# A change to a kernel

A Trainium2 kernel in raw Bass. Each change is traced through the code before it is run; then its result is given, and at the end why.

## The inputs

The reference program's inputs, by name, type and shape:

~~~text
x: float32 [2500, 256]
src: int32 [40000]
dst: int32 [40000]
edge_attr_64: float32 [40000, 64]
edge_type_8: int32 [40000]
edge_weight: float32 [40000]
L0_gnn_basis: float32 [4, 256, 256]
L0_gnn_comp: float32 [8, 4]
L0_gnn_loop_weight: float32 [256, 256]
L0_gnn_bias_param: float32 [256]
L0_ffn_router_w1: float32 [256, 128]
L0_ffn_router_b1: float32 [128]
L0_ffn_router_w2: float32 [128, 6]
L0_ffn_router_b2: float32 [6]
L0_ffn_expert_w1: float32 [6, 256, 256]
L0_ffn_expert_b1: float32 [6, 256]
L0_ffn_expert_w2: float32 [6, 256, 256]
L0_ffn_expert_b2: float32 [6, 256]
L0_ffn_expert_w3: float32 [6, 256, 256]
L0_ffn_expert_b3: float32 [6, 256]
L1_gnn_Wq: float32 [256, 256]
L1_gnn_bq: float32 [256]
L1_gnn_Wk: float32 [256, 256]
L1_gnn_bk: float32 [256]
L1_gnn_Wv: float32 [256, 256]
L1_gnn_bv: float32 [256]
L1_gnn_We: float32 [64, 32]
L1_gnn_be: float32 [32]
L1_gnn_Wo: float32 [256, 256]
L1_gnn_bo: float32 [256]
L1_gnn_ln1_g: float32 [256]
L1_gnn_ln1_b: float32 [256]
L1_gnn_ln2_g: float32 [256]
L1_gnn_ln2_b: float32 [256]
L1_gnn_W1: float32 [256, 1024]
L1_gnn_b1: float32 [1024]
L1_gnn_W2: float32 [1024, 256]
L1_gnn_b2: float32 [256]
L1_gnn_alpha: float32 [1]
L1_gnn_beta: float32 [1]
L1_ffn_router_w: float32 [8, 256]
L1_ffn_w1: float32 [8, 256, 256]
L1_ffn_b1: float32 [8, 256]
L1_ffn_w2: float32 [8, 256, 256]
L1_ffn_b2: float32 [8, 256]
~~~

## The kernel

This version passes the check below. Parts that the changes do not touch are left out, as marked.

~~~python
from contextlib import ExitStack
import concourse.bass as bass
from concourse import mybir
P = 128
N = 2500
NT = -(-N // P)
NP = NT * P
BT = 4
BLK = BT * P
NB = NP // BLK
D = 256
DK = D // P
# ... lines 13 to 72 left out
def windows(nc, engine, g, i, first=0):
    _, at = nc.values_load_multi_w_load_instructions(
        g.win[0:1, ds(i * G + first, G)], engines=[engine], min_val=0, max_val=NP,
        skip_runtime_bounds_check_because="a window starts at an edge's node, or at NP")
    return at
def ds(a, n):
    return bass.ds(a, n)
# ... lines 80 to 96 left out
def stage_load(nc, d, g):
    with ExitStack() as ctx:
# ... lines 99 to 108 left out
        with nc.Block(no_gpsimd_drain=True) as block:
            @block.sync
            def _(sp):
                sp.dma_start(ahead[:, :], d.line).then_inc(line_loaded, 16)
                for dst, src in ((g.dstI[:, :], d.dst), (g.typI[:, :], d.typ), (g.srcI[:, 0:ET], d.src), (g.ew[:, :], d.ew)):
# ... lines 114 to 150 left out
def stage_sort(nc, d, g):
    RN = 512
    with ExitStack() as ctx:
# ... lines 154 to 167 left out
        place = m.sb("place", [P, 1], I32)
# ... lines 169 to 177 left out
        with nc.Block(no_gpsimd_drain=True) as block:
            @block.gpsimd
            def _(pool):
                with pool.If(pool.value_load(g.flags[0:1, 0:1], min_val=0, max_val=1)):
# ... lines 182 to 184 left out
                    with pool.Fori(0, ET) as t:
                        pool.wait_ge(rec_ready, t + 1)
                        settle(pool)
                        nc.gpsimd.indirect_dma_start(d.sorted[:, :], bass.IndirectOffsetOnAxis(ap=place[:, 0:1], axis=0),
# ... lines 189 to 211 left out
            def _(dve):
                with dve.If(dve.value_load(g.flags[0:1, 0:1], min_val=0, max_val=1)):
# ... lines 214 to 249 left out
                    with dve.Fori(0, ET) as i:
# ... lines 251 to 258 left out
                        nc.vector.tensor_tensor(place[:, :], part[:, 0:1], rank[:, ds(i, 1)], ALU.add)
                        for c, from_ in enumerate((g.srcI, g.dstI, g.typI, g.ew)):
# ... lines 261 to 266 left out
                    with dve.Fori(0, ET) as i:
                        dve.wait_ge(back, i * 16 + 16)
                        for c, to in enumerate((g.srcI, g.dstI, g.typI, g.ew)):
# ... lines 270 to 308 left out
RINGC = 9
# ... lines 310 to 314 left out
B0 = (2,) * 10
# ... lines 316 to 318 left out
NB0 = len(B0)
READY_AFTER = [min((NG // NT + 1) * T0[b + 1], NG - 1) for b in range(NB0)]
# ... lines 321 to 333 left out
def stage_tables(nc, d, g):
    with ExitStack() as ctx:
# ... lines 336 to 380 left out
        place = {chunk: c for c, chunk in enumerate(made)}
# ... lines 382 to 390 left out
        with nc.Block(no_gpsimd_drain=True) as block:
            @block.gpsimd
            def _(pool):
# ... lines 394 to 402 left out
                nc.gpsimd.memset(g.srcI[:, ET:KS + G], 0).then_inc(shapes_ready, 1)
# ... lines 404 to 410 left out
            def _(dve):
# ... lines 412 to 443 left out
                def take(tile, j):
                    c = place[tile, j]
# ... lines 446 to 537 left out
                nc.vector.scalar_tensor_tensor(out=g.idx0[:, 0:ET], in0=g.srcI[:, 0:ET], scalar=float(NREL), in1=g.typI[:, :],
# ... lines 539 to 573 left out
                with dve.If(over):
                    with dve.Fori(0, XS) as k:
# ... lines 576 to 578 left out
                        nc.vector.tensor_copy(g.srcI[:, ds(k + ET, 1)], g.srcI[:, ds(tl, 1)]).then_inc(moved, 1)
                    dve.wait_ge(moved, XS)
            @block.scalar
            def _(act):
# ... lines 583 to 588 left out
                def take(tile, j):
                    c = place[tile, j]
# ... lines 591 to 619 left out
            def _(pe):
# ... lines 621 to 625 left out
                def chunk(tile, j):
# ... lines 627 to 629 left out
                    c = place[tile, j]
# ... lines 631 to 695 left out
def index_copies(nc, act, g, ixs, got, copied, i, slots=range(G)):
    for b in slots:
        act.wait_ge(got[b], i * 16 + 16)
        settle(act)
        nc.scalar.copy(ixs[:, b:b + 1], g.srcI[:, ds(i * G + (G + b), 1)]).then_inc(copied, 1)
def first_indices(nc, g, ixs, copied):
    for b in range(G):
        nc.scalar.copy(ixs[:, b:b + 1], g.srcI[:, b:b + 1]).then_inc(copied, 1)
def gathers(nc, pool, g, ring, ixs, table, got, copied, free, per, i):
    for b in range(G):
# ... lines 706 to 708 left out
        nc.gpsimd.indirect_dma_start(ring[:, b, :], None, table[:, :],
                                     bass.IndirectOffsetOnAxis(ap=ixs[:, b:b + 1], axis=0)).then_inc(got[b], 16)
# ... lines 711 to 717 left out
def stage_all_windows0(nc, d, g):
    with ExitStack() as ctx:
# ... lines 720 to 728 left out
        with nc.Block(no_gpsimd_drain=True) as block:
# ... lines 730 to 739 left out
            def _(pool):
                nc.gpsimd.memset(zero[:, :], 0.0).then_inc(zero_ready, 1)
                pool.wait_ge(zeroed, 32)
                with pool.Fori(0, KS) as i:
                    pool.wait_ge(copied, i + 1)
                    settle(pool)
                    nc.gpsimd.indirect_dma_start(hg[:, :], None, d.h[:, :],
                                                 bass.IndirectOffsetOnAxis(ap=ixs[:, 0:1], axis=0)).then_inc(got, 16)
# ... lines 748 to 776 left out
        t.mark(nc.vector.tensor_reduce(out, r.p[:, :, 0:n], AX.X, op))
        t.wait(dve)
    def spread(v):
        return v.unsqueeze(2).to_broadcast([P, bt, n])
    if bias is None:
        t.mark(nc.vector.tensor_copy(r.p[:, :, :], psL))
    else:
        t.mark(nc.vector.tensor_tensor(r.p[:, :, :], psL, bias.unsqueeze(1).to_broadcast([P, bt, n]), ALU.add))
    t.wait(dve)
    red(r.m[:, :, 0], ALU.max)
    nc.vector.tensor_tensor(r.p[:, :, :], r.p[:, :, :], spread(r.m[:, :, 0]), ALU.subtract).then_inc(r.shifted, 1)
    dve.wait_ge(r.p_ready, last * i + 1)
    red(r.m[:, :, 0], ALU.add)
    t.mark(nc.vector.reciprocal(r.m[:, :, 1], r.m[:, :, 0]))
    t.wait(dve)
    t.mark(nc.vector.tensor_tensor(r.p[:, :, :], r.p[:, :, :], spread(r.m[:, :, 1]), ALU.mult))
    t.wait(dve)
    for j in range(2):
        red(r.m[:, :, j], ALU.max)
        t.mark(nc.vector.tensor_tensor(r.k[:, j, :, :], r.p[:, :, :], spread(r.m[:, :, j]), ALU.is_equal))
        t.wait(dve)
        t.mark(nc.vector.tensor_tensor(r.k[:, j, :, :], r.k[:, j, :, :], g.rev[:, 0:n].unsqueeze(1).to_broadcast([P, bt, n]), ALU.mult))
        t.wait(dve)
        t.mark(nc.vector.tensor_reduce(r.m[:, :, 2], r.k[:, j, :, :], AX.X, ALU.max))
        t.wait(dve)
        t.mark(nc.vector.tensor_tensor(r.k[:, j, :, :], r.k[:, j, :, :], spread(r.m[:, :, 2]), ALU.is_equal))
        t.wait(dve)
        if j == 0:
            t.mark(nc.vector.scalar_tensor_tensor(out=r.p[:, :, :], in0=r.k[:, 0, :, :], scalar=-2.0, in1=r.p[:, :, :],
                                                  op0=ALU.mult, op1=ALU.add))
            t.wait(dve)
def mix_dve(nc, dve, r, t, n, g1, g2, done, bt=BT):
    def spread(v):
        return v.unsqueeze(2).to_broadcast([P, bt, n])
    nc.vector.tensor_tensor(r.k[:, 0, :, :], r.k[:, 0, :, :], spread(g1), ALU.mult)
    t.mark(nc.vector.tensor_tensor(r.k[:, 1, :, :], r.k[:, 1, :, :], spread(g2), ALU.mult))
    t.wait(dve)
    nc.vector.tensor_tensor(r.gate[:, :, :], r.k[:, 0, :, :], r.k[:, 1, :, :], ALU.add).then_inc(done, 1)
def vec(g, name, k=0):
    c = COL[name][0] + k
    return g.cols[:, c:c + 1]
def row(g, name):
    return g.rows[:, ROW[name][0]:ROW[name][1]]
BEGIN0 = (8.50, 18.21, 26.73, 38.53, 45.39, 52.68, 59.85, 67.35, 74.08, 80.63)
PACE0 = (12.94, 10.92, 15.34, 11.02, 11.48, 10.69, 10.69, 10.36, 10.73, 11.53)
GROUP0 = {
    "PE": (("group", 0.127),),
    "DVE": (("halves", 0.124), ("prepare", 0.781),),
    "ACT": (("odd", -0.018),),
    "SP": (("store", 2.347),),
}
BLOCK0 = {
    "PE": (("turn", 0, 0.199), ("hidden", 0, 0.252), ("A", 0, 0.281), ("logits", 0, 0.297), ("A", 1, 0.304), ("B", 0, 0.338),
           ("A", 2, 0.364), ("gateT", 0, 0.365), ("B", 1, 0.372), ("A", 3, 0.382), ("bias", 0, 0.435), ("C", 0, 0.464), ("C", 1, 0.489),
           ("B", 2, 0.497), ("A", 4, 0.569), ("B", 3, 0.622), ("C", 2, 0.646), ("A", 5, 0.679), ("C", 3, 0.703), ("B", 4, 0.735),
           ("B", 5, 0.753), ("C", 4, 0.829), ("q", 2, 0.864), ("C", 5, 0.900), ("turn2", 0, 1.255), ("q", 3, 1.298), ("q", 0, 1.306),
           ("q", 1, 1.351)),
    "DVE": (("norm", 0, -0.000), ("normed", 0, 0.078), ("gates", 0, 0.303), ("C", 0, 0.509), ("C", 1, 0.583), ("C", 2, 0.654),
           ("C", 3, 0.797), ("C", 4, 0.847), ("C", 5, 0.897), ("addx", 0, 1.023), ("post", 0, 1.030), ("post1", 0, 1.066),
           ("post2", 0, 1.142), ("q", 0, 1.286), ("q", 1, 1.286), ("rest", 0, 1.341), ("q", 3, 1.344), ("low", 0, 1.492),
           ("biases", 0, 1.528), ("q", 2, 1.605)),
    "ACT": (("std", 0, 0.017), ("turn", 0, 0.211), ("hidden", 0, 0.239), ("A", 0, 0.281), ("gates", 0, 0.288), ("A", 1, 0.304),
           ("gateT", 0, 0.309), ("B", 0, 0.338), ("A", 2, 0.364), ("B", 1, 0.372), ("A", 3, 0.382), ("bias", 0, 0.424), ("B", 2, 0.497),
           ("A", 4, 0.569), ("B", 3, 0.622), ("A", 5, 0.679), ("B", 4, 0.735), ("B", 5, 0.753), ("std1", 0, 1.042), ("std2", 0, 1.095),
           ("turn2", 0, 1.287), ("high", 0, 1.327), ("mid", 0, 1.377)),
    "SP": (("kv", 0, 1.675), ("q3", 0, 1.684), ("xu", 0, 2.404)),
}
def order0(groups, engine):
    out = []
    for b in range(NB0):
        out += [(BEGIN0[b] + PACE0[b] * place, what, b, e) for what, e, place in BLOCK0[engine] if what != "q" or e < B0[b]]
    for i in range(groups):
        out += [(i + place, what, i, 0) for what, place in GROUP0[engine]]
    out.sort(key=lambda piece: piece[0])
    return [piece[1:] for piece in out]
def stage_sums_experts(nc, d, g, redo):
    with ExitStack() as ctx:
        p = "re0" if redo else "ex0"
        m = Mem(nc, ctx, p)
        if not redo:
            hg = m.sb("hg", [P, RING0, D])
            oh = m.sb("oh", [P, 3, TP, WG])
            part = m.sb("part", [WG, SUMS, D])
            odd = m.sb("odd", [WG, 2, D])
            qrow = m.sb("qrow", [P, WQ])
            dT16 = m.sb("dT16", [P, 3, P], BF16)
            rep = m.sb("rep", [P, 2, SG, H])
            dT = m.sb("dT", [P, 2, P])
            mk = m.sb("mk", [P, 4, MK], BF16)
            db = m.sb("db", [WQ, 2, TP * P], BF16)
            ohT = m.sb("ohT", [WQ, 2, TP * P], BF16)
            boB = m.sb("boB", [P, DK, P])
            ne = m.sb("ne", [P, 2, P])
        stat = m.sb("stat", [P, BT0, 6])
        mv = m.sb("mv", [P, BT0, 2])
        std = m.sb("std", [P, BT0])
        rstd = m.sb("rstd", [P, BT0])
        stat2 = m.sb("stat2", [P, BT0, 6])
        mv2 = m.sb("mv2", [P, BT0, 2])
        std2 = m.sb("std2", [P, BT0])
        rstd2 = m.sb("rstd2", [P, BT0])
        r = Names()
        r.p, r.m, r.k, r.gate, r.gateT = (m.sb("r_p", [P, BT0, E0]), m.sb("r_m", [P, BT0, 4]), m.sb("r_k", [P, 2, BT0, E0]),
                                          m.sb("gate", [P, BT0, E0]), m.sb("gateT", [E0, BLK0]))
        r.shifted, r.p_ready = m.cleared_sem("shifted"), m.cleared_sem("p_ready")
        xn = m.sb("xn", [P, BT0, D])
        xn2 = m.sb("xn2", [P, BT0, D])
        xT = m.sb("xT", [P, DK, BLK0])
        x2T = m.sb("x2T", [P, DK, BLK0])
        rhT = m.sb("rhT", [P, BLK0])
        h1 = m.sb("h1", [P, 2, DK, BLK0])
        h2 = m.sb("h2", [P, 2, DK, BLK0])
        acc = m.sb("acc", [P, BT0, D])
        qkv = m.sb("qkv", [P, BT0, 3 * D])
        q3 = m.sb("q3", [P, BT0, 3, D], BF16)
        rest = xn2
        psG = m.ps("psG", [P, 512])
        psW = m.ps("psW", [P, 2, 512])
        psH = m.ps("psH", [P, 3, 512])
        psC = m.ps("psC", [P, 2 * BT0, D])
        psD, psM = (psC[:, 2 * j:2 * j + 2, :].rearrange("p a c -> p (a c)") for j in range(2))
        turns = psW[:, 0, :].rearrange("p (k c) -> p k c", k=DK)
        mixed = psW[:, 0, :].rearrange("p (t c) -> p t c", t=BT0)
        got = [] if redo else [m.cleared_sem(f"got{b}") for b in range(RING0)]
        oh_stored, db_got, ohT_stored, mk_stored = ([] if redo else [m.cleared_sem(f"{name}{j}") for j in range(n)]
                                                    for name, n in (("oh_stored", 3), ("db_got", 2), ("ohT_stored", 2), ("mk_stored", 4)))
        names = ("oh_ready", "summed", "odd_ready", "part_ready", "stored", "joined", "filled", "qrow_ready", "grp_turned", "grp_ready", "grp_stored", "rep_ready",
                 "rep_turned", "dT_ready", "ne_ready", "cut_ready", "ohT_ready", "boB_ready", "bo_made", "ab_ready",
                 "biased", "xu_stored", "x_loaded", "sums_loaded",
                 "norm_chain", "gate_chain", "post_chain", "var_ready", "std_ready", "var2_ready", "std2_ready", "xn_ready", "xn2_ready",
                 "turned", "turned2", "xT_ready", "x2T_ready", "hidden", "rhT_ready", "logits", "gate_ready", "gate_turned", "gateT_ready",
                 "bias_mixed", "acc_ready", "acc_free", "half_made", "half_ready", "c_ready", "c_used", "qkv_made", "qkv_ready",
                 "high_ready", "rest_ready", "mid_ready", "q3_ready", "kv_stored", "q3_stored", "later")
        s = Names()
        (s.oh_ready, s.summed, s.odd_ready, s.part_ready, s.stored, s.joined, s.filled, s.qrow_ready, s.grp_turned, s.grp_ready, s.grp_stored, s.rep_ready,
         s.rep_turned, s.dT_ready, s.ne_ready, s.cut_ready, s.ohT_ready, s.boB_ready, s.bo_made, s.ab_ready,
         s.biased, s.xu_stored, s.x_loaded, s.sums_loaded,
         s.norm_chain, s.gate_chain, s.post_chain, s.var_ready, s.std_ready, s.var2_ready, s.std2_ready, s.xn_ready, s.xn2_ready,
# ... lines 915 to 918 left out
        LAST = NB0 - 1
# ... lines 920 to 928 left out
        orders = {engine: order0(0 if redo else NG, engine) for engine in ("PE", "DVE", "ACT", "SP")}
        half = {}
        for what, b, e in orders["PE"]:
            if what in ("A", "B"):
                half[what, b, e] = len(half)
        assert [v for v in orders["PE"] if v[0] in ("A", "B")] == [v for v in orders["ACT"] if v[0] in ("A", "B")]
        before, last = {}, None
        for what, b, e in orders["PE"]:
# ... lines 937 to 947 left out
        with nc.Block(no_gpsimd_drain=True) as block:
            @block.gpsimd
            def _(pool):
                if not redo:
# ... lines 952 to 962 left out
                    for t in range(TE):
                        if t >= RING0 and t % TP == 0:
                            pool.wait_ge(s.summed, (t - RING0) // TP + 1)
                        nc.gpsimd.indirect_dma_start(hg[:, t % RING0, :], None, d.h[:, :],
                                                     bass.IndirectOffsetOnAxis(ap=g.idx0[:, t:t + 1], axis=0)).then_inc(got[t % RING0], 16)
# ... lines 968 to 973 left out
            def _(dve):
# ... lines 975 to 1038 left out
                def norm(b):
                    t = Tally(s.norm_chain, b, 3)
                    dve.wait_ge(s.sums_loaded, 16 * (NB0 if redo else b + 1))
                    if redo:
                        dve.wait_ge(s.x_loaded, 16 * NB0)
# ... lines 1044 to 1123 left out
                def program(_):
                    if not redo:
# ... lines 1126 to 1132 left out
                        nc.vector.memset(mk[:, :, :], -FAR).then_inc(s.filled, 1)
# ... lines 1134 to 1140 left out
                        dve.wait_ge(s.filled, 1)
                        dve.wait_ge(s.ab_ready, 1)
                    for what, b, e in orders["DVE"]:
# ... lines 1144 to 1165 left out
                        if what == "biases":
# ... lines 1167 to 1234 left out
            def _(pe):
# ... lines 1236 to 1319 left out
                def program(_):
# ... lines 1321 to 1330 left out
                    for what, b, e in orders["PE"]:
# ... lines 1332 to 1368 left out
            def _(sp):
# ... lines 1370 to 1397 left out
                def program(_):
                    if redo:
                        for b in range(NB0):
# ... lines 1401 to 1403 left out
                        sp.wait_ge(s.sums_loaded, 16 * NB0)
# ... lines 1405 to 1413 left out
                    for what, b, e in orders["SP"]:
# ... lines 1415 to 1438 left out
                        if what == "kv":
# ... lines 1440 to 1442 left out
                            sp.dma_start(d.kv[rows_of(b), :].rearrange("(t p) c -> p t c", p=P), qkv[:, 0:B0[b], D:3 * D]).then_inc(s.kv_stored, 16)
                        if what == "xu":
# ... lines 1445 to 1453 left out
                    sp.wait_ge(s.kv_stored, 16 * NB0)
                    sp.wait_ge(s.q3_stored, 16 * NB0)
                    sp.wait_ge(s.xu_stored, 32 * NB0)
# ... lines 1457 to 1470 left out
SLOT1 = {
    "PE": (("sums", -0.271), ("feat", -0.236), ("cols", -0.027), ("turnS", 0.247), ("carry", 0.444), ("turnR", 0.580), ("ends", 0.830), ("ques", 0.900)),
    "DVE": (("carry", -0.498), ("add", -0.280), ("sub", -0.216), ("rows", -0.102), ("halves", 0.049), ("weigh", 0.145), ("max0", 0.160), ("scan", 0.184), ("max1", 0.229), ("mul", 0.311), ("back", 0.449), ("red", 0.629)),
    "ACT": (("odd", -0.123), ("exp", 0.044), ("pw", 0.245), ("feat", 0.502), ("scale", 1.507)),
    "SP": (("loadE", -0.087), ("loadQ", 0.100), ("store", 0.737), ("masks", 0.950)),
}
BLOCK1 = {
    "PE": (("att", 0, -0.093), ("wo", 0, 0.425), ("turnN", 0, 1.334), ("f", 0, 2.377), ("f", 1, 2.442), ("f", 2, 2.513), ("y", 0, 2.976),
# ... lines 1479 to 1483 left out
    "DVE": (("att", 0, -0.202), ("wo", 0, 0.407), ("norm", 0, 5.512), ("logits", 0, 6.502), ("mix", 0, 6.996), ("C", 0, 7.608),
# ... lines 1485 to 1490 left out
    "SP": (("out", 0, 14.900),),
# ... lines 1492 to 1494 left out
def order1(slots, engine):
    out = []
    for b in range(NC):
        at = start1(b, slots)
        if engine == "SP":
            out.append((at - 1, "load", b, min(max(at - 1 - LAG, 0), NG)))
        out += [(at + place, what, b, e) for what, e, place in BLOCK1[engine]]
    for i in range(slots):
        out += [(i + place, what, i, 0) for what, place in SLOT1[engine]]
    out.sort(key=lambda piece: piece[0])
    return [piece[1:] for piece in out]
def stage_attention(nc, d, g, redo):
    with ExitStack() as ctx:
        m = Mem(nc, ctx, "rea" if redo else "att")
        if not redo:
            kv = m.sb("kv", [P, RINGC * TP, 2 * D + H])
# ... lines 1511 to 1521 left out
            ends = m.sb("ends", [1, 2, H + P])
# ... lines 1523 to 1555 left out
        kv_got = [] if redo else [m.cleared_sem(f"kv_got{b}") for b in range(RINGC)]
        in_got = [m.cleared_sem(f"in_got{b}") for b in range(INS)]
        eft_got = [m.cleared_sem(f"eft_got{b}") for b in range(INS)]
        oh_got = [m.cleared_sem(f"oh_got{b}") for b in range(3)]
        mk_got = [m.cleared_sem(f"mk_got{b}") for b in range(2)]
        blk_got = [m.cleared_sem(f"blk_got{b}") for b in range(2)]
        names = ("filled", "q_ready", "ep_made", "ep_ready", "added", "product", "reduced", "s_ready", "turned", "scanned", "m_ready",
                 "ends_turned", "rows_chain", "rows_ready", "cols_made", "cols_ready", "first_in", "r_ready", "r_turned", "d_ready", "p_ready",
                 "fac_in", "fac_ready", "pw_ready", "pv_ready", "carried", "crow_ready", "summed", "odd_ready", "part_ready", "stored", "joined",
                 "den_chain", "att_ready", "att_turned", "aT_ready", "a_made", "u_ready", "norm_chain", "var_ready", "std_ready", "xn_ready",
                 "turned2", "xT_ready", "h_made", "h_ready", "y_made", "y_used", "x_ready", "norm3_chain", "var3_ready", "std3_ready", "xn3_ready",
                 "turned3", "x3T_ready", "logits", "gate_chain", "gate_ready", "gate_turned", "gateT_ready", "bias_mixed", "acc_ready",
                 "a1_made", "h1_ready", "c_ready", "c_used", "out_ready", "out_stored")
        s = Names()
        (s.filled, s.q_ready, s.ep_made, s.ep_ready, s.added, s.product, s.reduced, s.s_ready, s.turned, s.scanned, s.m_ready,
         s.ends_turned, s.rows_chain, s.rows_ready, s.cols_made, s.cols_ready, s.first_in, s.r_ready, s.r_turned, s.d_ready, s.p_ready,
         s.fac_in, s.fac_ready, s.pw_ready, s.pv_ready, s.carried, s.crow_ready, s.summed, s.odd_ready, s.part_ready, s.stored, s.joined,
         s.den_chain, s.att_ready, s.att_turned, s.aT_ready, s.a_made, s.u_ready, s.norm_chain, s.var_ready, s.std_ready, s.xn_ready,
         s.turned2, s.xT_ready, s.h_made, s.h_ready, s.y_made, s.y_used, s.x_ready, s.norm3_chain, s.var3_ready, s.std3_ready, s.xn3_ready,
         s.turned3, s.x3T_ready, s.logits, s.gate_chain, s.gate_ready, s.gate_turned, s.gateT_ready, s.bias_mixed, s.acc_ready,
         s.a1_made, s.h1_ready, s.c_ready, s.c_used, s.out_ready, s.out_stored) = (m.cleared_sem(n) for n in names)
        psF, psL = psT[0:1, 0:P], psT[0:1, P:2 * P]
        psCol, psCarry = psT[:, P:P + 2], psT[0:1, P + 4:P + 4 + H * VW]
        orders = {engine: order1(0 if redo else SLOTS, engine) for engine in SLOT1}
        assert redo or all(e > DONE_AFTER[b] for what, b, e in orders["SP"] if what == "load")
        bank, before, last = {}, {}, {}
        used_at, held, when = [-3, -2, -1], set(), 0
        for what, b, e in orders["PE"]:
            for unit in {"att": ("turnA",), "wo": ("wo",), "turnN": ("turnN",), "f": ("f",), "turnX": ("turnX",), "A": ("A",),
                         "logits": ("logits",), "mix": ("gateT", "bias"), "C": ("C",), "y": ("y",)}.get(what, ()):
                when += 1
                if unit == "y" and e > 0:
                    if e == FK - 1:
                        held.clear()
                        used_at[bank["y", b, 0]] = when
                    continue
                n = min((n for n in range(3) if n not in held), key=lambda n: used_at[n])
                if unit == "y":
                    held.add(n)
                used_at[n] = when
                bank[unit, b, e] = n
                before[unit, b, e] = last.get(n)
                last[n] = (unit, b, e)
        def drained(unit, b, e):
            return {"turnA": (s.aT_ready, b + 1), "wo": (s.u_ready, b + 1), "turnN": (s.xT_ready, b + 1), "f": (s.h_ready, b * FK + e + 1),
                    "y": (s.y_used, b + 1), "turnX": (s.x3T_ready, b + 1), "A": (s.h1_ready, 2 * (b * E1 + e) + 2),
                    "logits": (s.gate_chain, b * 21 + 1), "gateT": (s.gateT_ready, b + 1), "bias": (s.acc_ready, b + 1),
                    "C": (s.c_used, BC * (b * E1 + e) + BC)}[unit]
        def used(b):
            return CB - (NP - N if b == NC - 1 else 0)
        def tiles(i):
            return range(i * TP, min((i + 1) * TP, TE))
        def joins(j):
            return j - -(-j // SGG)
        def softmax(i, step):
            n = i // SGG - 1
            return n if i % SGG == step and 0 <= n < NSG else None
        with nc.Block(no_gpsimd_drain=True) as block:
            @block.gpsimd
            def _(pool):
                if not redo:
                    def join(j):
                        if j % SGG == 0:
                            return
                        at = pool.value_load(g.win[0:1, j * TP:j * TP + 1], min_val=0, max_val=NP)
                        pool.wait_ge(s.part_ready, j + 1)
                        pool.wait_ge(s.stored, 16 * j)
                        if joins(j):
                            pool.wait_ge(s.joined, 16 * joins(j))
                        nc.gpsimd.dma_start(d.o[ds(at, 1), :], part[0:1, j % 3, :], accum_op=ALU.add).then_inc(s.joined, 16)
                    for t in range(TE):
                        i = t // TP
                        if i >= RINGC and t % TP == 0:
                            pool.wait_ge(s.summed, i - RINGC + 1)
                        elif i >= 3 and t % TP == 0:
                            pool.wait_ge(s.added, i - 2)
                        nc.gpsimd.indirect_dma_start(kv[:, t % (RINGC * TP), H:H + 2 * D], None, d.kv[:, :],
                                                     bass.IndirectOffsetOnAxis(ap=g.srcI[:, t:t + 1], axis=0)).then_inc(kv_got[i % RINGC], 16)
                        if i >= RINGC and t % TP == 0:
                            join(i - RINGC)
                    for j in range(NG - RINGC, NG):
                        join(j)
                    pool.wait_ge(s.joined, 16 * joins(NG))
            @block.vector
            def _(dve):
                def heads(i):
                    return S[:, i // SGG % 2, i % SGG * TP:(i % SGG + 1) * TP, :]
                def keys(i):
                    return kv[:, i % RINGC * TP:i % RINGC * TP + TP, H:H + D]
                def add(i):
                    dve.wait_ge(kv_got[i % RINGC], 64 * (i // RINGC) + 16 * len(tiles(i)))
                    dve.wait_ge(s.ep_ready, i + 1)
                    k = keys(i).rearrange("p t (a c) -> p t a c", c=DH)
                    nc.vector.tensor_tensor(k, k, epb[:, i % 2, :, :].unsqueeze(2).to_broadcast([P, TP, H, DH]), ALU.add).then_inc(s.added, 1)
                def multiply(i):
                    dve.wait_ge(s.added, i + 1)
                    dve.wait_ge(s.q_ready, i + 1)
                    nc.vector.tensor_tensor(keys(i), keys(i), psQ[:, :, :], ALU.mult).then_inc(s.product, 1)
                def reduce(i):
                    dve.wait_ge(s.product, i + 1)
                    if i // SGG >= 2:
                        dve.wait_ge(s.d_ready, i // SGG - 1)
                    nc.vector.tensor_reduce(heads(i), keys(i).rearrange("p t (a c) -> p t a c", c=DH), AX.X, ALU.add).then_inc(s.reduced, 1)
                def scan(n):
                    dve.wait_ge(s.turned, n + 1)
                    dve.wait_ge(mk_got[n % 2], 16 * (n // 2 + 1))
                    if n >= 1:
                        dve.wait_ge(s.r_ready, n)
                    nc.vector.tensor_tensor_scan(fwd[:, :], mk[:, n % 2, 0:P], psT[:, 0:P], -FAR, ALU.add, ALU.max).then_inc(s.scanned, 1)
                def scan_back(n):
                    dve.wait_ge(s.scanned, n + 1)
                    nc.vector.tensor_tensor_scan(M[:, ::-1], mk[:, n % 2, P:0:-1], fwd[:, ::-1], -FAR, ALU.add, ALU.max).then_inc(s.m_ready, 1)
                def rows(n):
                    t = Tally(s.rows_chain, n, 3)
                    dve.wait_ge(s.ends_turned, n + 1)
                    if n == 0:
                        dve.wait_ge(s.filled, 1)
                    else:
                        dve.wait_ge(s.cols_made, n)
                        nc.vector.tensor_copy(ends[:, n % 2, 0:H], ends[:, (n + 1) % 2, P:P + H])
                    t.mark(nc.vector.tensor_copy(ends[:, n % 2, H:H + P], psL))
                    t.mark(nc.vector.tensor_tensor(fs[:, 0:P - H].rearrange("p (t a) -> p t a", a=H), psF[:, H:P].rearrange("p (t a) -> p t a", a=H),
                                                   g.cont[0:1, n * SG + 1:(n + 1) * SG].unsqueeze(2).to_broadcast([1, SG - 1, H]), ALU.add))
                    t.wait(dve)
                    t.mark(nc.vector.tensor_tensor(lc[:, :, :], ends[:, n % 2, 0:P].rearrange("p (t a) -> p t a", a=H),
                                                   g.cont[0:1, n * SG:(n + 1) * SG].unsqueeze(2).to_broadcast([1, SG, H]), ALU.add))
                    nc.vector.tensor_tensor(lnew[:, :], ends[:, n % 2, H:H + P], fs[:, :], ALU.max)
                    t.wait(dve)
                    nc.vector.tensor_tensor(fnew[:, :], psF, lc[:, :, :].rearrange("p t a -> p (t a)"), ALU.max).then_inc(s.rows_ready, 1)
                    t.close()
                def factor(n):
                    dve.wait_ge(s.rows_ready, n + 1)
                    if n >= 2:
                        dve.wait_ge(s.crow_ready, n - 2)
                    nc.vector.tensor_tensor(fac[:, n % 2, :], lc[:, 0, :], fnew[:, 0:H], ALU.subtract).then_inc(s.fac_in, 1)
                def columns(n):
                    dve.wait_ge(s.cols_made, n + 1)
                    nc.vector.tensor_copy(col[:, :], psCol).then_inc(s.cols_ready, 1)
                def maximum(n, part_of):
                    if part_of == 0:
                        dve.wait_ge(s.cols_ready, n + 1)
                        if n >= 1:
                            dve.wait_ge(s.r_turned, n)
                        nc.vector.scalar_tensor_tensor(out=R[:, :], in0=mk[:, n % 2, HEAD:HEAD + P], scalar=col[:, 0:1], in1=M[:, :],
                                                       op0=ALU.add, op1=ALU.max).then_inc(s.first_in, 1)
# ... lines 1701 to 1719 left out
                def weigh(i):
                    n = i // SGG
                    dve.wait_ge(s.p_ready, n + 1)
                    b = i % RINGC * TP
                    nc.vector.tensor_tensor(kv[:, b:b + TP, 0:H * VW].rearrange("p t (a c) -> p t a c", c=VW)[:, :, :, 0:DH],
                                            kv[:, b:b + TP, H + D:H + 2 * D].rearrange("p t (a c) -> p t a c", c=DH),
# ... lines 1726 to 1823 left out
                def program(_):
                    if not redo:
                        nc.vector.memset(ends[:, :, :], -FAR)
                        nc.vector.memset(fs[:, :], -FAR)
                        nc.vector.memset(S[:, :, :, :], 0.0).then_inc(s.filled, 1)
                        dve.wait_ge(s.filled, 1)
                    for what, b, e in orders["DVE"]:
# ... lines 1831 to 1897 left out
            def _(act):
                def features(i):
                    act.wait_ge(s.ep_made, i + 1)
                    if i >= 2:
                        act.wait_ge(s.added, i - 1)
                    nc.scalar.copy(epb[:, i % 2, :, :].rearrange("p (a t) c -> p t a c", a=2),
                                   psE[:, 0:P].rearrange("p (t a c) -> p t a c", a=2, c=DH)).then_inc(s.ep_ready, 1)
# ... lines 1905 to 1913 left out
                def program(_):
                    if not redo:
                        features(0)
                    for what, b, e in orders["ACT"]:
# ... lines 1918 to 1924 left out
                        if what == "pw":
                            i, j = b, b - LAG
                            if 0 <= j + 1 < NG:
                                n = j + 1
                                b = n % RINGC * TP
                                act.wait_ge(s.p_ready, n // SGG + 1)
                                nc.scalar.copy(kv[:, b:b + TP, 0:H * VW].rearrange("p t (a c) -> p t a c", c=VW)[:, :, :, DH],
# ... lines 1932 to 1943 left out
                        if what == "feat":
                            i, j = b, b - LAG
                            if i + 1 < NG:
                                features(i + 1)
# ... lines 1948 to 1958 left out
                        if what == "f":
                            act.wait_ge(s.h_made, b * FK + e + 1)
                            nc.scalar.activation(h[:, e % 4, 0:used(b)], psR[:, bank["f", b, e], 0:used(b)], ACT.Gelu, bias=vec(g, "gb1", e)).then_inc(s.h_ready, 1)
                        if what == "norm":
                            root(std3, mv3, s.var3_ready, s.std3_ready, b)
                        if what == "turnX":
                            act.wait_ge(s.turned3, b + 1)
                            nc.scalar.copy(t3[:, :, :].rearrange("p k c -> p (k c)"), psR[:, bank["turnX", b, 0], :]).then_inc(s.x3T_ready, 1)
                        if what == "A":
                            n = b * E1 + e
                            act.wait_ge(s.a1_made, n + 1)
                            for k in range(DK):
                                nc.scalar.activation(h1[:, n % 3, k, 0:used(b)], psR[:, bank["A", b, e], k * CB:k * CB + used(b)], ACT.Gelu,
                                                     bias=vec(g, "mb1", 2 * e + k)).then_inc(s.h1_ready, 1)
                        if what == "logits":
                            act.wait_ge(r.shifted, b + 1)
                            nc.scalar.activation(r.p[:, :, :], r.p[:, :, :], ACT.Exp).then_inc(r.p_ready, 1)
                        if what == "mix":
                            act.wait_ge(s.gate_turned, b + 1)
                            nc.scalar.copy(r.gateT[:, :], psR[0:E1, bank["gateT", b, 0], 0:CB]).then_inc(s.gateT_ready, 1)
                program(act)
            @block.tensor
            def _(pe):
                def queries(i):
                    pe.wait_ge(in_got[i % INS], 32 * (i // INS + 1))
                    if i >= 1:
                        pe.wait_ge(s.product, i)
                    for t in range(TP):
                        ins = nc.tensor.matmul(psQ[:, t, :], ohT[:, i % INS, t * P:(t + 1) * P], qw[:, i % INS, :], start=True, stop=True)
                    ins.then_inc(s.q_ready, 1)
                def features(i):
                    pe.wait_ge(eft_got[i % INS], 32 * (i // INS + 1))
                    if i >= 1:
                        pe.wait_ge(s.ep_ready, i)
                    for c in range(TP // 2):
                        ins = nc.tensor.matmul(psE[:, c * 2 * DH:(c + 1) * 2 * DH], eft[:, i % INS, c * P:(c + 1) * P], g.we[:, :],
                                               start=True, stop=True)
                    ins.then_inc(s.ep_made, 1)
                def sums(i):
                    pe.wait_ge(oh_got[i % 3], 16 * (i // 3 + 1))
                    pe.wait_ge(s.pv_ready, i + 1)
                    pe.wait_ge(s.pw_ready, i + 1)
                    if i >= 1:
                        pe.wait_ge(s.part_ready, i)
                    carries = i >= 1 and i % SGG == 0
                    second = i * TP + 1
                    for t in (i * TP, second, i * TP + 3, i * TP + 2) if carries else tiles(i):
                        at = t % 2 * (P // 2)
                        if carries and t == i * TP + 2:
                            pe.wait_ge(s.crow_ready, i // SGG)
                            nc.tensor.matmul(psG[0:1, 0:H * VW], g.ident[0:1, 0:1], crow[:, :, :].rearrange("p a c -> p (a c)"), start=False, stop=False)
                        ins = nc.tensor.matmul(psG[at:at + WG, 0:H * VW], oh[:, i % 3, t % TP, :], kv[:, t % (RINGC * TP), 0:H * VW],
                                               start=(t <= second), stop=(t >= tiles(i)[-1] - 1))
                    ins.then_inc(s.summed, 1)
                def take(unit, b, e):
                    if before[unit, b, e]:
                        pe.wait_ge(*drained(*before[unit, b, e]))
                    return psR[:, bank[unit, b, e], :]
                def turned(out, v):
                    for k in range(DK):
                        for q in range(BC):
                            ins = nc.tensor.transpose(out[:, k * CB + q * P:k * CB + (q + 1) * P], v[:, q, k * P:(k + 1) * P], g.ident[:, :])
                    return ins
                def program(_):
                    if not redo:
                        pe.wait_ge(g.loaded1, 16 * N_LOADED1)
                        queries(0)
                        features(0)
                    for what, b, e in orders["PE"]:
                        if what == "turnS":
                            i, j = b, b - LAG
                            if (n := softmax(i, 0)) is not None:
                                pe.wait_ge(s.s_ready, min(NG, (n + 1) * SGG))
                                if n >= 1:
                                    pe.wait_ge(s.d_ready, n)
                                if n >= 2:
                                    pe.wait_ge(s.crow_ready, n - 1)
                                nc.tensor.transpose(psT[:, 0:P], S[:, n % 2, :, :].rearrange("p t a -> p (t a)"), g.ident[:, :]).then_inc(s.turned, 1)
                        if what == "sums":
                            i, j = b, b - LAG
                            if 0 <= j < NG:
                                sums(j)
                        if what == "cols":
                            i, j = b, b - LAG
                            if (n := softmax(i, 1)) is not None:
                                pe.wait_ge(s.rows_ready, n + 1)
                                nc.tensor.matmul(psCol[:, 0:1], fnew[:, :], g.ident[0:1, 0:1], start=True, stop=True)
                                nc.tensor.matmul(psCol[:, 1:2], lnew[:, :], g.ident[0:1, 0:1], start=True, stop=True).then_inc(s.cols_made, 1)
                        if what == "ques":
                            i, j = b, b - LAG
                            if i + 1 < NG:
                                queries(i + 1)
                        if what == "feat":
                            i, j = b, b - LAG
                            if i + 1 < NG:
                                features(i + 1)
                        if what == "ends":
                            i, j = b, b - LAG
                            if (n := softmax(i, 0)) is not None:
                                pe.wait_ge(s.m_ready, n + 1)
                                nc.tensor.transpose(psF, M[:, 0:1], g.ident[:, :])
                                nc.tensor.transpose(psL, M[:, P - 1:P], g.ident[:, :]).then_inc(s.ends_turned, 1)
                        if what == "turnR":
                            i, j = b, b - LAG
                            if (n := softmax(i, 1)) is not None:
                                pe.wait_ge(s.r_ready, n + 1)
                                nc.tensor.transpose(psT[:, 0:P], R[:, :], g.ident[:, :]).then_inc(s.r_turned, 1)
                        if what == "carry":
                            i, j = b, b - LAG
                            if 0 < j + 1 < NG and (j + 1) % SGG == 0:
                                n = (j + 1) // SGG
                                pe.wait_ge(s.part_ready, j + 1)
                                pe.wait_ge(s.d_ready, n + 1)
                                nc.tensor.matmul(psCarry, g.follow[0:WG, j:j + 1], part[:, j % 3, :], start=True, stop=True).then_inc(s.carried, 1)
                        if what == "att":
                            out = take("turnA", b, e)
                            pe.wait_ge(s.att_ready, b + 1)
                            turned(out, n1).then_inc(s.att_turned, 1)
                        if what == "wo":
                            out = take("wo", b, e)
                            pe.wait_ge(s.aT_ready, b + 1)
                            for q in range(BC):
                                for k in range(DK):
                                    ins = nc.tensor.matmul(out[:, q * D:(q + 1) * D], t1[:, k, q * P:(q + 1) * P], g.wo[:, k, :], start=(k == 0), stop=(k == DK - 1))
                            ins.then_inc(s.a_made, 1)
                        if what == "turnN":
                            out = take("turnN", b, e)
                            pe.wait_ge(s.xn_ready, b + 1)
                            turned(out, n1).then_inc(s.turned2, 1)
                        if what == "f":
                            out = take("f", b, e)
                            if b == 0 and e == 0:
                                pe.wait_ge(g.f_loaded, 32 * FK)
                            if e == 0:
# ... lines 2093 to 2150 left out
            def _(sp):
# ... lines 2152 to 2157 left out
                def load_features(i, features):
                    if i >= INS:
                        sp.wait_ge(s.ep_made, i - INS + 1)
                    for a in range(2):
                        sp.dma_start(eft[a * ED:(a + 1) * ED, i % INS, :],
                                     features[:, (2 * i + a) * (TP // 2 * P):(2 * i + a + 1) * (TP // 2 * P)]).then_inc(eft_got[i % INS], 16)
# ... lines 2164 to 2183 left out
                def steps(features):
                    if not redo:
                        load_features(0, features)
                        load_queries(0)
                        load_features(1, features)
# ... lines 2189 to 2193 left out
                    for what, b, e in orders["SP"]:
# ... lines 2195 to 2211 left out
                        if what == "loadE" and b + INS < NG:
                            load_features(b + INS, features)
# ... lines 2214 to 2238 left out
def stage_all_windows1(nc, d, g):
    with ExitStack() as ctx:
        m = Mem(nc, ctx, "aw1")
        ixs = m.sb("ixs", [P, 1], I32)
        kv = m.sb("kv", [P, 2 * D])
# ... lines 2244 to 2250 left out
        with nc.Block(no_gpsimd_drain=True) as block:
            @block.scalar
            def _(act):
                nc.scalar.copy(ixs[:, :], g.srcI[:, 0:1]).then_inc(copied, 1)
                with act.Fori(0, KS) as i:
# ... lines 2256 to 2259 left out
                    nc.scalar.copy(ixs[:, :], g.srcI[:, ds(i + 1, 1)]).then_inc(copied, 1)
            @block.gpsimd
            def _(pool):
                nc.gpsimd.memset(zero[:, :], 0.0).then_inc(zero_ready, 1)
                pool.wait_ge(zeroed, 32)
                with pool.Fori(0, KS) as i:
                    pool.wait_ge(copied, i + 1)
                    settle(pool)
                    nc.gpsimd.indirect_dma_start(kv[:, :], None, d.kv[:, :],
                                                 bass.IndirectOffsetOnAxis(ap=ixs[:, 0:1], axis=0)).then_inc(got, 16)
# ... lines 2270 to 2282 left out
            def _(dve):
# ... lines 2284 to 2287 left out
                with dve.Fori(0, KS) as i:
# ... lines 2289 to 2293 left out
                    nc.vector.tensor_tensor(pv[:, :, 0:DH], kv[:, D:2 * D].rearrange("p (a c) -> p a c", c=DH),
# ... lines 2295 to 2303 left out
def stage_scores(nc, d, g):
    with ExitStack() as ctx:
# ... lines 2306 to 2325 left out
        with nc.Block(no_gpsimd_drain=True) as block:
# ... lines 2327 to 2342 left out
            def _(pool):
                edge_loops(nc, pool, g, lambda i: gathers(nc, pool, g, kg, ixs, d.kv, got, s.copied, s.with_ep, 4, i))
            @block.sync
            def _(sp):
                def body(i, extra, features):
                    at = windows(nc, mybir.EngineType.SP, g, i)
                    for h in range(2):
                        sp.wait_ge(s.ep_made, i * 2 + (h + 1))
                        settle(sp)
                        if not extra:
                            sp.dma_start(eft[0:ED, h, :], features[:, ds((i * G + 4 * h) * P, 4 * P)]).then_inc(eft_got[h], 64)
                        for j in range(4):
                            b = 4 * h + j
                            if extra:
                                tl = sp.value_load(g.tile[0:1, ds(i * G + b, 1)], min_val=0, max_val=ET - 1)
                                sp.dma_start(eft[0:ED, h, j * P:(j + 1) * P], features[:, ds(tl * P, P)]).then_inc(eft_got[h], 16)
# ... lines 2359 to 2362 left out
                def steps(features):
                    with sp.Fori(0, ET // G) as i:
                        body(i, False, features)
                    over = sp.value_load(g.over[0:1, 0:1], min_val=0, max_val=2 * NP)
                    with sp.If(over):
                        with sp.Fori(ET // G, KS // G) as i:
                            body(i, True, features)
# ... lines 2370 to 2446 left out
def stage_maximum(nc, d, g):
# ... lines 2448 to 2450 left out
    with ExitStack() as ctx:
# ... lines 2452 to 2467 left out
        filled = m.cleared_sem("filled")
# ... lines 2469 to 2472 left out
        with nc.Block(no_gpsimd_drain=True) as block:
            @block.gpsimd
            def _(pool):
# ... lines 2476 to 2478 left out
                nc.gpsimd.memset(flags[:, :], -BIG).then_inc(filled, 1)
# ... lines 2480 to 2507 left out
            def _(dve):
# ... lines 2509 to 2520 left out
                dve.wait_ge(filled, 1)
# ... lines 2522 to 2593 left out
def program(nc):
    d, g = Names(), Names()
    (d.x, d.src, d.dst, d.typ, d.ew, d.line, d.ef, d.eft, d.cols, d.rows, d.basis, d.loopw, d.rw1, d.rw2, d.w1, d.w2, d.w3, d.b3,
     d.wq, d.wk, d.wv, d.we, d.be, d.wo, d.f1, d.f2, d.rt, d.mw1, d.mw2, d.mb2) = \
        (nc.dram_tensor(f"in_{name}", shape, dt, kind="ExternalInput").ap() for name, (shape, dt) in IN.items())
    d.out = nc.dram_tensor("out_0", [NP, D], F32, kind="ExternalOutput").ap()
    d.kv = nc.dram_tensor("table_kv", [NP, 2 * D], F32).ap()
# ... lines 2601 to 2612 left out
    with ExitStack() as ctx:
# ... lines 2614 to 2624 left out
        g.srcI = m.sb("srcI", [P, KS + G], I32)
# ... lines 2626 to 2648 left out
        g.be = m.sb("be", [P, DH])
# ... lines 2650 to 2692 left out
def layout(i):
    import numpy as np
    def cat(names, shape):
        return np.concatenate([np.asarray(i[n]).reshape(shape) for n in names], axis=1)
# ... lines 2697 to 2707 left out
    out["line"] = np.ascontiguousarray(np.concatenate([line[:EP].reshape(P, LINE), line[LINE:][::LINE].reshape(P, 1)], axis=1))
# ... lines 2709 to 2714 left out
    out["rows"] = np.concatenate([cat(row[n], (1, -1)) for n in ROWS], axis=1)
# ... lines 2716 to 2730 left out
~~~

## The check

Each version is built for the chip and then run in the instruction-level simulator with its race detector on. The run must end, and the outputs must be finite and agree with the reference within bounds. A version can fail by a data race, a semaphore race, a deadlock, NaN or inf, wrong values, a read of memory that it has not written, or a refusal by the build. The simulator fills memory that was never written with NaN and refuses most reads of bytes that still belong to an earlier tile.

## Change 1, to the kernel above

~~~diff
--- before.py
+++ after.py
@@ -1623,6 +1623,8 @@
                         if joins(j):
                             pool.wait_ge(s.joined, 16 * joins(j))
                         nc.gpsimd.dma_start(d.o[ds(at, 1), :], part[0:1, j % 3, :], accum_op=ALU.add).then_inc(s.joined, 16)
+                    nc.gpsimd.memset(kv[:, :, :], 0.0).then_inc(s.filled, 1)
+                    pool.wait_ge(s.filled, 1)
                     for t in range(TE):
                         i = t // TP
                         if i >= RINGC and t % TP == 0:
@@ -1630,7 +1632,7 @@
                         elif i >= 3 and t % TP == 0:
                             pool.wait_ge(s.added, i - 2)
                         nc.gpsimd.indirect_dma_start(kv[:, t % (RINGC * TP), H:H + 2 * D], None, d.kv[:, :],
-                                                     bass.IndirectOffsetOnAxis(ap=g.srcI[:, t:t + 1], axis=0)).then_inc(kv_got[i % RINGC], 16)
+                                                     bass.IndirectOffsetOnAxis(ap=g.srcI[:, t:t + 1], axis=0), compute_op=ALU.add).then_inc(kv_got[i % RINGC], 16)
                         if i >= RINGC and t % TP == 0:
                             join(i - RINGC)
                     for j in range(NG - RINGC, NG):
~~~

### Trace

1. Hunk one adds, on the GpSimd queue before the gather loop of `stage_attention` (inside `if not redo:`), a memset of all of `kv` to 0.0 that increments `s.filled`, then `pool.wait_ge(s.filled, 1)`. Hunk two adds `compute_op=ALU.add` to the gather of `d.kv` rows into `kv[:, t % (RINGC * TP), H:H + 2 * D]`, which increments `kv_got[i % RINGC]`.

2. Legality. `kv` comes from `m.sb`, so it is SBUF and GpSimd may write it. An accumulating DMA must be issued from GpSimd, as the Trainium skill's DMA page says, and this one is. The existing `join` also accumulates, under the name `accum_op` on a plain DMA; no printed line shows whether the indirect form takes `compute_op`, so no refusal rests on it. No tile is added, so space is unchanged. With `redo` neither line is built, so the absent `kv` is never named.

3. Who else touches `s.filled`? In the vector program: `nc.vector.memset(S[:, :, :, :], 0.0).then_inc(s.filled, 1)`, followed by `dve.wait_ge(s.filled, 1)`; later `rows(0)` waits `dve.wait_ge(s.filled, 1)`. Before the change this was one increment, 0 to 1, so a wait at 1 named exactly the `S` memset. Now there are two increments, 0 to 2, and every wait still asks for 1.

4. Are the two increments ordered? GpSimd memsets `kv` as its first printed action in the block, with no wait before it. DVE memsets `ends`, `fs`, `S`, with no printed wait on GpSimd. Nothing shown relates one memset to the other. So `pool.wait_ge(s.filled, 1)` can be met by the DVE increment, and `dve.wait_ge(s.filled, 1)` by the GpSimd one.

5. Consequence on the GpSimd side. `kv` has 36 tile slots if TP is 4 (`64 * (i // RINGC)` is 16 per tile over 4 tiles), each `2 * D + H`, above 512 elements: more than 18432 elements per partition. If DVE's memsets finish first, the wait passes with the `kv` memset still running, and the gather for t=0 reads and writes `kv[:, 0, H:H + 512]`. Does queue order cover it? The GPSIMD page of the Trainium skill says consecutive Pool instructions do not synchronise the cores, and that completion gates only a wait on the instruction's own semaphore. So that order is not given.

6. Consequence on the DVE side. If GpSimd's increment comes first, DVE passes with `S`, `ends` or `fs` unfinished. The skill's VectorE page says the engine's drain does not make a same-engine read-after-write safe.

7. Does any other new pair matter? ACT writes `kv[..., DH]` in `"pw"` after `s.p_ready`, and DVE's `add(i)` waits on `kv_got`; both come behind gathers, so they follow the memset only as far as the gathers do.

8. Ring trips of the gather. t=0: slot 0 should hold zero, so adding equals copying. With TP 4, t=36 gives i=9, slot 0 again, after `pool.wait_ge(s.summed, 1)`. By then slot 0 was overwritten: `add` and `multiply` rewrote the keys in place, and `weigh` wrote `0:H * VW`, which reaches past H into the key columns. No printed line zeroes the slot again. So the second lap adds new rows to old products, and the value columns `H + D:H + 2 * D` add to the previous gather where nothing cleared them. From group 9 on the values are finite but wrong, as they are on the last lap too. Does a deadlock precede it? The counts of `kv_got` are unchanged, and `filled` reaches 2, so every wait is met.

9. Ranking. Wrong sums from group 9 are certain in the arithmetic, but show only in the final comparison. The ambiguous `s.filled` exists on every schedule at the start of the stage: two unordered increments and waits of 1 that either can meet. It is met before the second lap. The overlap of memset and gather in step 5 is a possible data race derived from the same confusion. The forecast is a semaphore race on `s.filled`, with wrong values standing behind it.

Verdict before the run: it fails with a semaphore race (chance of passing: 2 in 100).

### Result

The version failed with a semaphore race.

~~~text
SemaphoreRace: Pool (I-14701) waits for semaphore $133 att_filled >= 1, which can be met by Pool (I-14698) (incremented it to 1) and also by DVE (I-16725) (incremented it to 2): on hardware the wait may pass after either.
~~~

## Trying a fix

Steps 3 and 4 found it: in the message, Pool's I-14698 (the `kv` memset) and DVE's I-16725 (the `S` memset) both raise `att_filled`, which waits at 1 cannot tell apart. A semaphore for Pool alone cures it. Step 8's stale second lap needs zeroing before each reuse.

~~~diff
--- before.py
+++ after.py
@@ -1555,4 +1555,5 @@
         psR = m.ps("psR", [P, 3, 512])
         kv_got = [] if redo else [m.cleared_sem(f"kv_got{b}") for b in range(RINGC)]
+        kv_zeroed = None if redo else m.cleared_sem("kv_zeroed")
         in_got = [m.cleared_sem(f"in_got{b}") for b in range(INS)]
         eft_got = [m.cleared_sem(f"eft_got{b}") for b in range(INS)]
@@ -1624,10 +1625,13 @@
                             pool.wait_ge(s.joined, 16 * joins(j))
                         nc.gpsimd.dma_start(d.o[ds(at, 1), :], part[0:1, j % 3, :], accum_op=ALU.add).then_inc(s.joined, 16)
-                    nc.gpsimd.memset(kv[:, :, :], 0.0).then_inc(s.filled, 1)
-                    pool.wait_ge(s.filled, 1)
+                    nc.gpsimd.memset(kv[:, :, :], 0.0).then_inc(kv_zeroed, 1)
+                    pool.wait_ge(kv_zeroed, 1)
                     for t in range(TE):
                         i = t // TP
                         if i >= RINGC and t % TP == 0:
                             pool.wait_ge(s.summed, i - RINGC + 1)
+                            at = t % (RINGC * TP)
+                            nc.gpsimd.memset(kv[:, at:at + len(tiles(i)), H:H + 2 * D], 0.0).then_inc(kv_zeroed, 1)
+                            pool.wait_ge(kv_zeroed, i - RINGC + 2)
                         elif i >= 3 and t % TP == 0:
                             pool.wait_ge(s.added, i - 2)
~~~

`s.filled` returns to its one DVE increment. `kv_zeroed` is raised only by Pool: to 1 first, then to `i - RINGC + 2` for group i, each count awaited before the next. The refill memset covers just the columns and tiles that the gathers write, behind the same `s.summed` wait, so each addition starts from zero. One more semaphore is used; the remaining doubts are its allocation and how the accumulating gather behaves. Chance of passing: 86 in 100.

The patched version passed the check.

The run confirms that the semaphore race is gone and the outputs agree with the reference; the patched version was not run on a chip. A semaphore that only Pool raises cures the fault, and accumulation onto zero is kept. No run tested the refill memset alone, so its need is not proven by a run. Change 1 already made the gathers wait beside the first memset; the patch makes that wait name it, and adds one wait for each group from 9 on, for that group's refill.

## Why change 1 failed

The message shows a wait for at least 1 that either of two increments can meet. An increment that a wait does not count is safe when it is ordered after the wait, or after the increments that the wait counts; it races when it can help to meet the wait and is ordered after neither. Before the change the only printed increment of `s.filled` was the DVE one, so a wait at 1 could name no other producer.

On a chip the Pool wait may pass after either increment. If DVE's increment came first, the Pool wait would not cover the memset; the GPSIMD page of the Trainium skill says completion gates only what waits on the instruction's semaphore. If Pool's came first, `dve.wait_ge(s.filled, 1)` would no longer prove the DVE memsets finished. Neither was run on a chip.

The trace in hindsight. Steps 3 and 4 decided it, and they hold. Step 5 took TP as 4 from `64 * (i // RINGC)`; 9 times 4 is 36 slots, and 36 times 512 is 18432, so its numbers stand under that inference. Step 2's doubt whether the indirect form takes `compute_op` is settled: the patched version keeps it, was built and passed. The second fault, old ring contents added from group 9 on, was never shown by a run: the first check stopped before it, and the patched version zeroes the slots again before each reuse. It rests on no printed line zeroing a slot, with some `weigh` lines left out.

To carry over. When an added instruction increments an existing semaphore, list every other increment and every wait on it: if an increment that a wait does not count can help to meet it, and is ordered neither after the wait nor after the increments that it counts, that wait no longer names its producer.
